# A change to a kernel

A Trainium2 kernel in raw Bass. Each change is traced through the code before it is run; then its result is given, and at the end why.

## The inputs

The reference program's inputs, by name, type and shape:

~~~text
L0_attn_x: float32 [8, 1024, 256]
L0_attn_w_qkva: float32 [768, 256]
L0_attn_gamma: float32 [256]
L0_ffn_router_w: float32 [256, 8]
L0_ffn_w0_kernel: float32 [8, 256, 1368]
L0_ffn_w1_kernel: float32 [8, 256, 1368]
L0_ffn_wo_kernel: float32 [8, 1368, 256]
~~~

## The kernel

This version passes the check below. Parts that the changes do not touch are left out, as marked.

~~~python
from contextlib import ExitStack
import numpy as np
import concourse.bass as bass
from concourse import mybir
F32 = mybir.dt.float32
F32R = mybir.dt.float32r
BF16 = mybir.dt.bfloat16
I32 = mybir.dt.int32
ALU = mybir.AluOpType
ACT = mybir.ActivationFunctionType
AXX = mybir.AxisListType.X
P = 128
# ... lines 13 to 32 left out
class Chain:
    def __init__(self, eng, sem, per):
        self.eng, self.sem, self.per = eng, sem, per
    def begin(self, turn, done=0):
        self.turn, self.n = turn, done
    def link(self, instruction):
        self.n += 1
        instruction.then_inc(self.sem, 1)
        wait(self.eng, self.sem, self.turn, self.per, self.n)
    def end(self):
        assert self.n == self.per, (self.n, self.per)
def lines(ap):
    return ap.rearrange("p (i q c) -> p q i c", q=4, c=4)
def build(nc, x_in, w_qkva, gamma_in, router_in, w0_in, w1_in, wo_in, out):
    G, S, D = x_in.shape
    E, _, H = w0_in.shape
    CAP = (2 * S // E + 3) // 4 * 4
    KD = D // P
    TILES = S // P
    HT = TILES // 2
    T = HT * P
    NCH = 3 * D // P
    HC = -(-H // P)
    SHORT = 8
# ... lines 57 to 62 stand in the diff
    PW = D // NB
    GT1, GT2, EX1, TOK, SRC = range(5)
    ESLOTS = G * CAP
    NSLOT = E * ESLOTS
    FT = ESLOTS // T
    FJ = T // P
    NTOK = G * S
    UCOL = 2 * KD * P
    WCOL = UCOL + D
    STAGES = 4
    XSLOTS = 3
    XG = TILES * D
    LEAD = 96
    AHEAD = 12
    assert (G, KD, TILES, FT, T, FJ) == (8, 2, 8, 4, 512, 4) and E * 16 <= P
    assert HF == P // 2 and 0 < HR and GATE_REST + HR <= P
    slots = nc.dram_tensor("slots", [NSLOT + 4 * S, REC], F32, kind="Internal").ap()
    x2_rows = [nc.dram_tensor(f"x2_rows{t}", [2 * S + 1, D], F32, kind="Internal").ap() for t in range(FT)]
    out_rows = out.rearrange("g s c -> (g s) c")
    with ExitStack() as ctx:
        def sb(name, shape, dt=F32):
            return ctx.enter_context(nc.sbuf_tensor(name, shape, dt))
        def sem(name):
            return ctx.enter_context(nc.semaphore(name))
        xring = sb("xring", [P, XSLOTS * XG])
        rows2 = sb("rows2", [P, 2, FJ, D])
        rows = sb("rows", [P, 2, TILES, D])
        sb("lead", [P, LEAD])
        xn = sb("xn", [P, HT, D])
        def ahead(name):
            sb(name + "_lead", [P, P - AHEAD - 4])
            tile = sb(name, [P, 2 * KD * T + 8], F32R)[:, 4:4 + 2 * KD * T]
            sb(name + "_tail", [P, AHEAD - 4])
            return tile.rearrange("p (b k t) -> p b k t", b=2, k=KD)
        xThi = ahead("xThi")
        xTlo = ahead("xTlo")
        wThi = sb("wThi", [P, KD, 3 * D], F32R)
        wTlo = sb("wTlo", [P, KD, 3 * D], F32R)
        sig = sb("sig", [P, KD, T])
        y = sb("y", [P, 2, KD, T])
        z = sb("z", [P, 2, KD, T])
        x2nT = sb("x2nT", [P, KD, T])
        whi = sb("whi", [P, HC, UCOL], F32R)
# ... lines 106 to 111 stand in the diff
        before = sb("before", [P, P], BF16)
        ones = sb("ones", [P, P], BF16)
        router = sb("router", [P, KD, E])
        gamma = sb("gamma", [P, KD])
        halves = sb("halves", [P, 2, HT])
        rank = sb("rank", [P, E])
        dump = sb("dump", [P, 2, 2 * TILES])
        tokid = sb("tokid", [P, TILES])
        expert_no = sb("expert_no", [P, 1])
        st1 = sb("st1", [P, 2, HT, 6])
        mv1 = sb("mv1", [P, 2, HT, 2])
        ve1 = sb("ve1", [P, 2, HT])
        sc1 = sb("sc1", [P, 2, 2, HT])
        nb1 = sb("nb1", [P, 2, 2, HT])
        st2 = sb("st2", [P, 2, HT, 6])
        mv2 = sb("mv2", [P, 2, HT, 2])
        ve2 = sb("ve2", [P, 2, HT])
        sc2 = sb("sc2", [P, 2, HT])
        nb2 = sb("nb2", [P, 2, HT])
        mx = sb("mx", [P, TILES])
# ... lines 132 to 145 left out
        part = sb("part", [P, FJ, D])
        gsel = sb("gsel", [P, 2, FJ])
        gslot = sb("gslot", [P, 2, FJ])
        records = sb("records", [P, RING, TILES, REC])
        slot_records = sb("slot_records", [P, FT, FJ, REC])
        fill = sb("fill", [P, 2, FJ, REC])
        zero = sb("zero", [P, D // P])
        wraw = rows[:, 0].rearrange("p j c -> p (j c)")[:, 0:NCH * D].rearrange("p (c d) -> p c d", c=NCH)
        ysb = xring[:, 0:2 * FJ * D].rearrange("p (b j c) -> p b j c", b=2, j=FJ)
        gel = sig
        hf = y[:, 0]
        value_low, value = y[0:HF, 1, 0, :], y[0:HF, 1, 1, :]
        def columns(hc):
            return P if hc != SHORT else HS
        def first_column(hc):
            return hc * P - (P - HS if hc > SHORT else 0)
# ... lines 162 to 164 left out
        pieces = rows[:, 0].rearrange("p j c -> p (j c)").rearrange("p (b j s c) -> p b j s c", b=2, j=FJ, s=NB)
        def moved(n):
            return 16 * NB * NB * ((n - FT) // 2 + 1)
        bank = [ctx.enter_context(nc.psum_tensor(f"bank{i}", [P, 512], F32)) for i in range(8)]
# ... lines 169 to 176 left out
        def in_drain(e, t):
            return e == 0 and t < 2
        KEPT = range(5, HC)
        SPARE = {5: 0, 6: 1, 7: 2}
        assert (HC, KEPT[-1], UCOL) == (11, 10, T)
        def final(e, t):
            return e == E - 1 and t == FT - 1
        def h_high(e, t, hc):
            if final(e, t) and hc in SPARE:
                return whi[:, SPARE[hc], :]
            return hhi[:, hc % 3, :]
        def h_low(e, t, hc):
            if final(e, t) and hc in SPARE:
                return wlo[:, SPARE[hc], :]
            return hlo[:, hc % 3, :]
# ... lines 192 to 194 left out
        def wq_part(w, n):
            return w[:, :, WQ_ORDER[n] * D:(WQ_ORDER[n] + 1) * D]
        def up_gate(e, t, hc):
            return bank[2] if (HC * t + hc) % 2 == 0 or in_drain(e, t) else bank[6]
        def up_value(e, t, hc):
            return bank[0] if e > 0 and (HC * t + hc) % 2 else bank[3]
        def y_half(e, t, j):
            if in_drain(e, t):
                return yb[j // 2][:, (j % 2) * D:(j % 2 + 1) * D]
            return yb[j][:, 0:D]
        def bank_user(e, t, hc):
            c = HC * t + hc
            return c - 1 if in_drain(e, t) or (e, t, hc) == (0, 2, 0) else c - 2
# ... lines 208 to 256 left out
        w_staged = [sem(f"w_staged{i}") for i in range(STAGES)]
        w_hi0 = sem("w_hi0")
        w_split0 = sem("w_split0")
        w_hi = sem("w_hi")
        w_split = sem("w_split")
        rows_loaded = [sem(f"rows_loaded{i}") for i in range(2)]
        rest_made = sem("rest_made")
# ... lines 264 to 277 left out
        h_lo = sem("h_lo")
        down = sem("down")
# ... lines 280 to 285 left out
        def xslot(g, h, j, n=1):
            at = (g.value % XSLOTS) * XG + (h * HT + j) * D
            return xring[:, bass.ds(at, n * D)]
# ... lines 289 to 296 left out
        def live(i, ahead):
            return 0 <= i.value + ahead < G
        def experts(eng, fn):
            for e in range(E):
                fn(e, e == E - 1)
        def weight_loads(sync, e, hc):
            n, at = columns(hc), first_column(hc)
            c = slice(at, at + n)
            s = hc % STAGES
            if hc == SHORT:
                order = "o (k p) h -> p (o k) h" if e == 0 else "o (p k) h -> p (o k) h"
                blocks = short_blocks(stage[:, s, 0:UCOL])
                for w, b, to, a, m in ((w0_in, 0, 0, 0, HF), (w1_in, 0, HF, HF, HR),
                                       (w0_in, 0, GATE_REST, HF, HR), (w1_in, KD, 0, 0, HF)):
                    sync.dma_start(blocks[:, b:b + KD, to:to + m],
                                   w[bass.ds(e, 1), :, at + a:at + a + m].rearrange(order, p=P)).then_inc(
                                       w_staged[s], 16)
            else:
                for k, w in enumerate((w0_in, w1_in)):
                    order = "o (k p) h -> p (o k) h" if e == 0 else "o (p k) h -> p (o k) h"
# ... lines 317 to 329 stand in the diff
        @block.sync
        def _(sync):
            def ring_half(g, h):
                at = (g.value % XSLOTS) * XG + h * HT * D
                return xring[:, bass.ds(at, HT * D)].rearrange("p (j c) -> p j c", j=HT)
            def load_x(g, h):
                if g.value >= XSLOTS:
                    wait(sync, x1_stored[h], g, 16, -16 * (XSLOTS - 1))
                    wait(sync, norm2, g, 2, -2 * XSLOTS + h + 1)
                wait(sync, x_loaded[h], g, 16, 0)
                sync.dma_start(
                    ring_half(g, h),
                    x_in[bass.ds(g.value, 1), h * T:(h + 1) * T, :].rearrange("o (j p) c -> p (o j) c", p=P),
                ).then_inc(x_loaded[h], 16)
            def store_x1(g, h):
                wait(sync, x1_done, g, 2, h + 1)
                wait(sync, x1_stored[h], g, 16, 0)
                sync.dma_start(
                    out[bass.ds(g.value, 1), h * T:(h + 1) * T, :].rearrange("o (j p) c -> p (o j) c", p=P),
                    ring_half(g, h),
                ).then_inc(x1_stored[h], 16)
            def first_weights(a, b):
                for hc in range(a, b):
                    sync.wait_ge(w_split0, chunk_before(hc) + 1)
                    weight_loads(sync, 0, hc)
            def store_x2(g, h):
                wait(sync, norm2, g, 2, h + 1)
                wait(sync, x2_stored[h], g, 16, 0)
                at = g.parity * S + h * T
                sync.dma_start(x2_rows[g.value // 2][at:at + T, :].rearrange("(j p) c -> p j c", p=P),
                               rows[:, g.parity, h * HT:(h + 1) * HT, :]).then_inc(x2_stored[h], 16)
            def empty_slots():
                tile_slots = slots[0:NSLOT, :].rearrange("(e t p j) c -> t p e (j c)", e=E, t=FT, j=FJ)
                for t in range(FT):
                    src = fill[:, t // 2, :, :].rearrange("p j c -> p (j c)")
                    sync.dma_start(tile_slots[t], src.unsqueeze(1).to_broadcast([P, E, FJ * REC])).then_inc(emptied, 16)
                    sync.dma_start(x2_rows[t][2 * S:2 * S + 1, :].rearrange("o (p c) -> p (o c)", p=P),
                                   zero[:, :]).then_inc(emptied, 16)
            def move_pieces(n):
                p = n % 2
                sync.wait_ge(rows_loaded[p], 16 * FJ * (n // 2 + 1))
# ... lines 371 to 385 left out
            for hc in range(STAGES):
# ... lines 387 to 397 left out
            def load_records(e, t):
# ... lines 399 to 404 left out
                src = slots[0:NSLOT, :].rearrange("(e s) c -> e s c", e=E)[bass.ds(e, 1), t * T:(t + 1) * T, :]
# ... lines 406 to 423 left out
            sync.wait_ge(w_split0, HC)
            def expert(e, last):
                for t in range(FT):
# ... lines 427 to 430 left out
                    if t == FT - 1 and not last:
                        for hc in range(HC):
                            sync.wait_ge(w_split, HC * e + HC + chunk_before(hc) + 1)
                            weight_loads(sync, e + 1, hc)
                            if hc == STAGES:
# ... lines 436 to 439 left out
            sync.wait_ge(added, 16 * FJ * FT * E)
        @block.gpsimd
        def _(pool):
# ... lines 443 to 456 left out
            pool.iota(fill[:, :, :, SRC].bitcast(I32), pattern=[[0, 2], [0, FJ]], base=2 * S, channel_multiplier=0)
# ... lines 458 to 460 left out
            pool.iota(fill[:, 0, :, TOK].bitcast(I32), pattern=[[1, FJ]], base=NTOK - T, channel_multiplier=FJ)
            pool.iota(fill[:, 1, :, TOK].bitcast(I32), pattern=[[1, FJ]], base=0,
                      channel_multiplier=FJ).then_inc(fill_made, 1)
# ... lines 464 to 487 left out
            def scatter(a, b):
                for n in range(a, b):
# ... lines 490 to 496 left out
                    for k in range(2):
                        pool.indirect_dma_start(
                            slots[:, :], bass.IndirectOffsetOnAxis(sloti[:, g.ring(RING), k, t:t + 1], 0),
                            records[:, g.ring(RING), t, :], None).then_inc(scattered[t // HT][g.parity], 16)
            def gather(e, t):
# ... lines 502 to 510 left out
                for j in range(FJ):
                    idx = slot_records[:, t, j, SRC:SRC + 1].bitcast(I32)
                    pool.indirect_dma_start(rows2[:, p, j, :], None, x2_rows[t][:, :],
                                            bass.IndirectOffsetOnAxis(idx, 0)).then_inc(rows_loaded[p], 16)
# ... lines 515 to 544 left out
            pool.wait_ge(rows_loaded[1], 16 * FJ)
# ... lines 546 to 550 left out
            def adds(e, t):
                for j in range(FJ):
                    pool.wait_ge(y_read, FT * FJ * e + FJ * t + j + 1 + FJ)
                    idx = slot_records[:, t, j, TOK:TOK + 1].bitcast(I32)
                    pool.indirect_dma_start(out_rows, bass.IndirectOffsetOnAxis(idx, 0),
                                            ysb[:, t % 2, j, :], None, compute_op=ALU.add).then_inc(added, 16)
                if not final(e, t):
                    pool.wait_ge(added, 16 * FJ * FT * e + 16 * FJ * (t + 1))
# ... lines 559 to 575 left out
        def _(act):
            act.sem_inc(y_read, FJ)
# ... lines 578 to 594 left out
            def split1(g, h):
                if g.value == 0:
                    act.wait_ge(consts_loaded, 32)
                wait(act, t1, g, 2, h + 1)
                for k in range(KD):
                    act.activation(xThi[:, h, k, :], tA[k][:, :], ACT.Copy, scale=gamma[:, k:k + 1]).then_inc(split_hi, 1)
            def normalise2(g, h):
                wait(act, fac2, g, 2, h + 1)
                wait(act, x2_stored[h], g, 16, -16)
                wait(act, t2, g, 2, h - 3)
                for j in range(HT):
                    last = act.activation(rows[:, g.parity, h * HT + j, :], xslot(g, h, j), ACT.Identity,
                                          bias=nb2[:, h, j:j + 1], scale=sc2[:, h, j:j + 1])
                last.then_inc(norm2, 1)
            def read_t2(g, h):
                wait(act, t2, g, 2, h + 1)
                wait(act, logits, g, 2, h)
                for k in range(KD):
                    act.activation(x2nT[:, k, :], tC[k][:, :], ACT.Copy).then_inc(x2nT_done, 1)
            def exponent(g):
                wait(act, shifted, g, 1, 1)
                act.activation(ex[:, :, :], dl[:, :, :], ACT.Exp).then_inc(exps, 1)
# ... lines 617 to 626 stand in the diff
                    act.activation(xThi[:, t % 2, k, :], tr[:, :], ACT.Copy).then_inc(fx_hi, 1)
                else:
                    act.wait_ge(turned, KD * FT * (e - 1) + KD * t + k + 1)
                    act.activation(xThi[:, t % 2, k, :], rowsT[:, k, :], ACT.Copy).then_inc(fx_hi, 1)
            def step(i):
                A, B, C, Dg = live(i, 1), live(i, 0), live(i, -1), live(i, -2)
                first = first_chunks.get(i.value, ())
                if i.value == -1:
                    normalise1(Turn(0), 0)
                    projection_weights(1)
                    split1(Turn(0), 0)
                    projection_weights(2)
                    normalise1(Turn(0), 1)
                    sigmoid(Turn(0), 0, 0)
                    first_weights(0)
                    return
                if B:
                    split1(i, 1)
                if B and i.value > 0:
                    sigmoid(i, 0, 0)
# ... lines 647 to 671 left out
                    normalise1(i.plus(1), 1)
                for hc in first:
                    first_weights(hc)
            pipeline(step)
            act.wait_ge(scan_done, 4 * G)
            def drain(t, hc):
                if (t, hc) == (0, 1):
                    exponent(before_last)
                if (t, hc) == (0, 7):
                    normalise2(last_group, 0)
                if (t, hc) == (0, 8):
                    read_t2(last_group, 0)
                if (t, hc) == (0, 9):
                    normalise2(last_group, 1)
                if (t, hc) == (0, 10):
                    read_t2(last_group, 1)
                if (t, hc) == (1, 1):
                    exponent(last_group)
            def next_weights(e, hc):
# ... lines 691 to 697 stand in the diff
                    for hc in range(HC):
                        n = columns(hc)
                        c = HC * t + hc
                        act.wait_ge(up0, HC * FT * e + c + 1)
                        if hc == SHORT:
                            act.activation(gel[0:HF, hc % 2, :], up_gate(e, t, hc)[0:HF, :], ACT.Gelu_apprx_tanh)
                            act.activation(gel[HF:n, hc % 2, :], up_gate(e, t, hc)[GATE_REST:GATE_REST + HR, :],
                                           ACT.Gelu_apprx_tanh).then_inc(gelu_done, 1)
                            act.wait_ge(up1, HC * FT * e + c + 1)
                            act.activation(value_low, up_value(e, t, hc)[HF:2 * HF, :], ACT.Copy).then_inc(low_copied, 1)
                        else:
                            act.activation(gel[0:n, hc % 2, :], up_gate(e, t, hc)[0:n, :],
                                           ACT.Gelu_apprx_tanh).then_inc(gelu_done, 1)
                        act.wait_ge(mul_done, HC * FT * e + c + 1 + FREE_MUL)
                        user = c - 3 if hc >= 3 else c - hc - HC + max(q for q in range(HC) if q % 3 == hc)
                        if final(e, t) and hc in KEPT:
# ... lines 714 to 719 stand in the diff
                        if e == 0:
                            drain(t, hc)
                        if fetch and hc >= 3:
                            next_weights(e, hc - 3)
                        if e > 0 and t == 0 and hc < 3:
                            next_weights(e - 1, HC - 3 + hc)
                    act.wait_ge(gate_done, FT * e + t + 1)
                    act.wait_ge(y_read, FJ * (FT * e + t + 1))
                    if final(e, t):
                        act.wait_ge(rows_free, FT * e + t + 1)
                    if (e, t) == (0, 0):
                        for h in range(2):
                            act.wait_ge(x1_stored[h], 16 * G)
                    for j in range(FJ):
                        if final(e, t):
                            act.wait_ge(final_rows, j + 1)
                        elif j == FJ - 1:
                            act.wait_ge(down, HC * FT * e + HC * (t + 1) + FREE_DOWN)
                        else:
                            filled = j // 2 * 2 + 2 if in_drain(e, t) else j + 1
                            act.wait_ge(rows_done, (FJ - 1) * (FT * e + t) + min(filled, FJ - 1))
                        if in_drain(e, t) or final(e, t):
                            if j == FJ // 2 and not final(e, t):
                                act.wait_ge(down, HC * FT * e + HC * (t + 1) + FREE_DOWN)
                            act.activation(ysb[:, t % 2, j, :], y_half(e, t, j), ACT.Copy,
                                           scale=gslot[:, t % 2, j:j + 1]).then_inc(y_read, 1)
                        else:
                            act.activation(part[:, j, :], yb[j][:, D:2 * D], ACT.Copy,
# ... lines 748 to 750 left out
        def _(dve):
            dve.sem_inc(w_split, HC)
# ... lines 753 to 756 left out
            MIN_VAR = LN_EPS * NORM_MIN ** 2 / D
# ... lines 758 to 771 left out
            def factors1(g):
                wait(dve, pow1, g, 1, 3)
                dve.scalar_tensor_tensor(out=nb1[:, g.parity], in0=mv1[:, :, :, 0], scalar=-1.0, in1=sc1[:, g.parity],
                                         op0=ALU.mult, op1=ALU.mult).then_inc(fac1, 1)
# ... lines 776 to 778 left out
            def factors_half(g, h):
                dve.wait_ge(pow1, 2 * g.value + h + 1)
                dve.scalar_tensor_tensor(out=nb1[:, g.parity, h, :], in0=mv1[:, h, :, 0], scalar=-1.0,
                                         in1=sc1[:, g.parity, h, :], op0=ALU.mult, op1=ALU.mult).then_inc(fac1, 1)
            def split1(g, h, k):
                wait(dve, split_hi, g, 4, 2 * h + k + 1)
                dve.scalar_tensor_tensor(out=xTlo[:, h, k, :], in0=tA[k][:, :], scalar=gamma[:, k:k + 1],
                                         in1=xThi[:, h, k, :].bitcast(F32), op0=ALU.mult,
                                         op1=ALU.subtract).then_inc(split_lo, 1)
            def scan(g, h, ch):
# ... lines 789 to 791 left out
                dve.tensor_tensor_scan(y[:, h, ch, :], sig[:, ch, :], pkv[:, :],
                                       0.0 if h == 0 else y[:, 0, ch, T - 1:T], ALU.mult, ALU.add).then_inc(scan_done, 1)
            def outputs(g, h, ch):
# ... lines 795 to 798 left out
                dve.tensor_tensor(z[:, h, ch, :], pq[:, :], y[:, h, ch, :], ALU.mult).then_inc(z_done, 1)
            def residual(g, h, m):
                wait(dve, back, g, 2, h + 1)
                at = xslot(g, h, 2 * m, 2)
                ins = dve.tensor_tensor(at, at, tC[m][:, :], ALU.add)
# ... lines 804 to 819 left out
            def factors2(g, h):
                wait(dve, pow2, g, 2, h + 1)
                dve.scalar_tensor_tensor(out=nb2[:, h, :], in0=mv2[:, h, :, 0], scalar=-1.0, in1=sc2[:, h, :],
                                         op0=ALU.mult, op1=ALU.mult).then_inc(fac2, 1)
# ... lines 824 to 833 left out
            def choice(g, n):
# ... lines 835 to 843 left out
                elif n == 1:
                    dve.tensor_tensor(dl[:, :, :], lg3, over_experts(mx[:, :]), ALU.subtract).then_inc(shifted, 1)
# ... lines 846 to 849 left out
                elif n == 4:
                    dve.tensor_tensor(raw[:, :, :], ex[:, :, :], over_experts(rs[:, :]), ALU.mult).then_inc(choose_chain, 1)
# ... lines 852 to 856 left out
                elif n in (7, 13):
                    dve.tensor_tensor(dl[:, :, :], eq[:, :, :], ranks, ALU.mult).then_inc(choose_chain, 1)
# ... lines 859 to 863 left out
                elif n == 10:
                    dve.scalar_tensor_tensor(out=flat(ex[:, :, :]), in0=flat(first_mask), scalar=0.0,
                                             in1=flat(raw[:, :, :]), op0=ALU.is_equal,
                                             op1=ALU.mult).then_inc(choose_chain, 1)
# ... lines 868 to 873 left out
            def placing(g, n):
# ... lines 875 to 879 left out
                elif n == 1:
                    dve.tensor_tensor(pos[:, 0, :, :], cum[:, 0, 0:TILES, :], first_mask, ALU.mult)
# ... lines 882 to 886 left out
                elif n == 3:
                    wait(dve, cum_read, g, 1, 1)
                    dve.tensor_tensor(pos[:, 1, :, :], pos[:, 1, :, :], second_mask, ALU.mult).then_inc(place_chain, 1)
# ... lines 890 to 893 left out
                elif n == 5:
# ... lines 895 to 897 left out
                    dve.scalar_tensor_tensor(out=row_gates, in0=psel[:, :, :], scalar=float(CAP), in1=gate[:, :, :],
                                             op0=ALU.is_lt, op1=ALU.mult).then_inc(place_chain, 1)
                elif n == 6:
                    dve.scalar_tensor_tensor(out=slotf[:, :, :], in0=top[:, :, :], scalar=-float(ESLOTS),
                                             in1=psel[:, :, :], op0=ALU.mult, op1=ALU.add).then_inc(place_chain, 1)
                elif n == 7:
                    wait(dve, place_chain, g, 7, 5)
                    dve.scalar_tensor_tensor(out=slotf[:, :, :].rearrange("p k t -> p (k t)"),
                                             in0=slotf[:, :, :].rearrange("p k t -> p (k t)"),
                                             scalar=float(E * ESLOTS + g.value * CAP), in1=dump[:, g.parity],
                                             op0=ALU.add, op1=ALU.subtract).then_inc(place_chain, 1)
                elif n == 8:
                    wait(dve, place_chain, g, 7, 6)
                    dve.scalar_tensor_tensor(out=slotf[:, :, :], in0=row_gates, scalar=0.0, in1=slotf[:, :, :],
                                             op0=ALU.not_equal, op1=ALU.mult).then_inc(place_chain, 1)
# ... lines 913 to 916 left out
                elif n == 10:
                    dve.tensor_scalar(row[:, :, EX1], top[:, 0, :], -1.0, float(E), ALU.mult, ALU.add)
# ... lines 919 to 921 left out
            def projection_weights(n):
# ... lines 923 to 928 left out
                dve.tensor_tensor(wq_part(wTlo, n), wq_raw(n), wq_part(wThi, n).bitcast(F32),
                                  ALU.subtract).then_inc(wq_lo, 1)
            def gates(e, t):
                dve.wait_ge(records_loaded[t], 16 * (e + 1))
                record = slot_records[:, t]
                dve.scalar_tensor_tensor(out=gsel[:, 0, :], in0=record[:, :, EX1], scalar=expert_no[:, :],
                                         in1=record[:, :, GT1], op0=ALU.is_equal, op1=ALU.mult)
                in_gate.begin(Turn(e), t)
                in_gate.link(dve.scalar_tensor_tensor(out=gsel[:, 1, :], in0=record[:, :, EX1],
                                                      scalar=expert_no[:, :], in1=record[:, :, GT2],
                                                      op0=ALU.not_equal, op1=ALU.mult))
                dve.tensor_tensor(gslot[:, t % 2, :], gsel[:, 0, :], gsel[:, 1, :], ALU.add).then_inc(gate_done, 1)
            def prepare(e, t, k):
                p = t % 2
                dve.wait_ge(fx_hi, KD * FT * e + KD * t + k + 1)
                dve.tensor_tensor(xTlo[:, p, k, :], tr[:, :] if e == 0 else rowsT[:, k, :],
                                  xThi[:, p, k, :].bitcast(F32), ALU.subtract).then_inc(fx_lo, 1)
            def turn_rows(e, t, k):
                n, p = FT * e + t, t % 2
# ... lines 948 to 953 stand in the diff
                                  ALU.subtract)
                if hc == SHORT:
                    high = short_blocks(whi[:, hc, :])[:, KD:2 * KD]
                    raw_value = short_blocks(stage[:, hc % STAGES, 0:UCOL])[:, KD:2 * KD]
                    dve.tensor_tensor(high[:, :, HF:2 * HF], raw_value[:, :, 0:HF], high[:, :, 0:HF].bitcast(F32),
                                      ALU.subtract)
# ... lines 960 to 967 stand in the diff
                variance_half(Turn(0), 0)
                factors_half(Turn(0), 0)
                projection_weights(0)
                statistics1(Turn(0), 1)
                spread1(Turn(0), 1)
                variance_half(Turn(0), 1)
                dve.wait_ge(consts_loaded, 32)
                for k in range(KD):
                    split1(Turn(0), 0, k)
                factors_half(Turn(0), 1)
                projection_weights(1)
                projection_weights(2)
                statistics1(Turn(1), 0)
                spread1(Turn(1), 0)
                variance_half(Turn(1), 0)
            def step(i):
                S, A, B, C, Dg = (live(i, n) for n in (2, 1, 0, -1, -2))
                first, ahead, back1, back2 = i.plus(2), i.plus(1), i.plus(-1), i.plus(-2)
                if C:
# ... lines 987 to 1124 left out
                    place(before_last, 0, 4)
                if (t, hc) == (0, 10):
                    place(before_last, 4, 12)
                if (t, hc) == (1, 0):
                    choose(last_group, 0, 2)
                if (t, hc) == (1, 2):
                    choose(last_group, 2, 9)
                if (t, hc) == (1, 3):
                    choose(last_group, 9, 16)
                if (t, hc) == (1, 5):
                    place(last_group, 0, 4)
                if (t, hc) == (1, 6):
                    place(last_group, 4, 12)
            def rows_out(e, t):
                dve.wait_ge(rows_free, FT * e + t + 1)
                for j in range(FJ):
                    dve.wait_ge(part_done, FJ * (FT * e + t - 2) + j + 1)
                    dve.scalar_tensor_tensor(out=ysb[:, t % 2, j, :], in0=y_half(e, t, j),
                                             scalar=gslot[:, t % 2, j:j + 1], in1=part[:, j, :],
                                             op0=ALU.mult, op1=ALU.add).then_inc(y_read, 1)
# ... lines 1145 to 1152 stand in the diff
                    for hc in range(HC):
                        n = columns(hc)
# ... lines 1155 to 1162 stand in the diff
                            dve.tensor_tensor(value, up_value(e, t, hc)[0:HF, :], value_low,
                                              ALU.add).then_inc(value_made, 1)
                            dve.wait_ge(value_made, FT * e + t + 1)
                            dve.tensor_tensor(hf[0:HF, hc % 2, :], value, gel[0:HF, hc % 2, :],
                                              ALU.mult).then_inc(mul_done, 1)
                        else:
# ... lines 1169 to 1176 stand in the diff
                            turn_rows(*divmod(FT * e + t + 1, FT), TURN.index(hc))
                        if hc == PREPARE[0] and t < FT - 1:
                            gates(e, t + 1)
                        elif hc == PREPARE[0] and not last:
                            in_gate.begin(Turn(e), FT)
                            in_gate.link(dve.tensor_scalar(expert_no[:, :], expert_no[:, :], 1.0, None, ALU.add))
                            gates(e + 1, 0)
                        if hc in PREPARE and (t < FT - 1 or not last):
                            prepare(*(e, t + 1) if t < FT - 1 else (e + 1, 0), PREPARE.index(hc))
                        if fetch and hc >= 3:
                            next_weights(e, hc - 3)
                        if e > 0 and t == 0 and hc < 3:
                            next_weights(e - 1, HC - 3 + hc)
                    if not (in_drain(e, t) or final(e, t)):
                        rows_out(e, t)
            experts(dve, expert)
        @block.tensor
        def _(pe):
            pe.sem_inc(down, FREE_DOWN)
            pe.wait_ge(consts_made, 1)
            PARTS = ((0, 0), (0, 1), (1, 0))
            PROJECTED = ((0, 0), (1, 0), (0, 1))
            def third(g, h, ch, part):
                n = 2 * h + ch
                if (g.value, n) == (0, 0):
                    pe.wait_ge(wq_lo, ("kv", "a", "q").index(part) + 1)
                if (g.value, n, part) == (0, 0, "kv"):
# ... lines 1204 to 1209 left out
                if part == "a":
                    wait(pe, sig_done, g, 4, n)
                    project(pa, 2, h, ch).then_inc(a_done, 1)
                elif part == "kv":
# ... lines 1214 to 1218 left out
            def project(dst, which, h, ch, parts=(0, 3)):
                cols = slice((which * KD + ch) * P, (which * KD + ch + 1) * P)
                for m in range(*parts):
                    wp, xp = PROJECTED[m]
                    for k in range(KD):
                        last = pe.matmul(lines(dst[:, :]), (wThi, wTlo)[wp][:, k, cols],
                                         lines((xThi, xTlo)[xp][:, h, k, :]),
# ... lines 1226 to 1239 left out
            def transpose_back(g, h):
# ... lines 1241 to 1245 left out
                for j in range(HT):
                    for k in range(KD):
                        at = (j % 2) * D + k * P
                        last = pe.transpose(tC[j // 2][:, at:at + P], z[:, h, k, j * P:(j + 1) * P], ident[:, :])
# ... lines 1250 to 1260 left out
            def route(g, h):
# ... lines 1262 to 1265 left out
                for j in range(HT):
                    for k in range(KD):
                        at = (h * HT + j) * E
                        last = pe.matmul(lg[:, at:at + E], x2nT[:, k, j * P:(j + 1) * P], router[:, k, :],
                                         start=k == 0, stop=k == KD - 1)
                last.then_inc(logits, 1)
            def count(g):
                wait(pe, masks, g, 1, 1)
                pe.matmul(cum, before[:, :], mask[:, :, :, :], start=True, stop=False)
                for t in range(TILES):
                    rest = TILES - t
                    last = pe.matmul(cum[:, :, t + 1:TILES + 1, :], ones[:, :],
                                     mask[:, :, t:t + 1, :].to_broadcast([P, 2, rest, E]),
# ... lines 1279 to 1287 left out
            def prepare(e, t, k):
# ... lines 1289 to 1291 left out
                if k == 0:
                    pe.wait_ge(rows_loaded[p], 16 * FJ * (t // 2 + 1))
                else:
                    pe.wait_ge(fx_lo, KD * FT * e + KD * t + k)
                for j in range(FJ):
# ... lines 1297 to 1363 left out
            pe.wait_ge(w_split0, HC)
            def up_chunk(e, t, hc):
                c = HC * t + hc
                if t == 0:
                    pe.wait_ge(w_split, HC * e + hc + 1)
# ... lines 1369 to 1371 left out
                if user in range(SHORT, HC * FT, HC):
                    pe.wait_ge(rest_made, FT * e + user // HC + 1)
# ... lines 1374 to 1379 left out
                n = P if hc != SHORT else GATE_REST + HR
                for m, (wp, xp) in enumerate(PARTS):
                    for k in range(KD):
                        at = k * P
                        last = pe.matmul(lines(up_gate(e, t, hc)[0:n, :]), (whi, wlo)[wp][:, hc, at:at + n],
                                         lines((xThi, xTlo)[xp][:, t % 2, k, :]),
                                         start=m == 0 and k == 0, stop=m == 2 and k == KD - 1)
                last.then_inc(up0, 1)
                if (e, t, hc) == (0, 0, 0):
                    pe.wait_ge(scan_done, 4 * G)
                else:
                    pe.wait_ge(mul_done, HC * FT * e + c + FREE_MUL - (1 if e > 1 or (e, c > 1) == (1, True) else 0))
                if hc == SHORT:
                    for xp, n in ((0, 2 * HF), (1, HF)):
                        for k in range(KD):
                            at = (KD + k) * P
                            last = pe.matmul(lines(up_value(e, t, hc)[0:n, :]), whi[:, hc, at:at + n],
                                             lines((xThi, xTlo)[xp][:, t % 2, k, :]),
                                             start=xp == 0 and k == 0, stop=xp == 1 and k == KD - 1,
                                             skip_group_check=True)
                    last.then_inc(up1, 1)
                    return
                for m, (wp, xp) in enumerate(PARTS):
                    for k in range(KD):
                        at = (KD + k) * P
                        last = pe.matmul(lines(up_value(e, t, hc)[:, :]), (whi, wlo)[wp][:, hc, at:at + P],
# ... lines 1406 to 1412 stand in the diff
                if in_drain(e, t) or final(e, t):
                    pe.matmul(lines(y_half(e, t, j)), high, lines(wo[0:n, hc, 0, :]),
                              start=hc == 0 and (final(e, t) or j % 2 == 0), stop=False, skip_group_check=True)
                    pe.matmul(lines(y_half(e, t, j)), high, lines(wo[0:n, hc, 1, :]),
                              start=False, stop=False, skip_group_check=True)
                else:
                    pe.matmul(lines(yb[j][:, :]), high, lines(wo[0:n, hc, :, :].rearrange("p s c -> p (s c)")),
                              start=hc == 0, stop=end, skip_group_check=True)
                return pe.matmul(lines(y_half(e, t, j)), low, lines(wo[0:n, hc, 0, :]),
                                 start=False, stop=end, skip_group_check=True)
            def down_chunk(e, t, hc):
                pe.wait_ge(h_lo, HC * FT * e + HC * t + hc + 1)
                if hc == 0:
                    pe.wait_ge(y_read, FT * FJ * e + FJ * t + FJ)
                if (e, t, hc) == (0, 0, 0):
# ... lines 1428 to 1433 stand in the diff
                        last.then_inc(rows_done, 1)
                last.then_inc(down, 1)
            def down_rows():
                e, t = E - 1, FT - 1
                done = HC * FT * e + HC * t
                pe.wait_ge(h_lo, done + HC - 1)
                for j, chunks in ((0, KEPT[:-1]), (1, KEPT[:2])):
                    for hc in chunks:
                        down_block(e, t, hc, j)
                pe.wait_ge(h_lo, done + HC)
                for j, chunks in enumerate((KEPT[-1:], KEPT[2:], KEPT, KEPT)):
                    for hc in chunks:
                        last = down_block(e, t, hc, j)
                    last.then_inc(final_rows, 1)
            def expert(e, last):
                for t in range(FT):
                    for hc in range(HC):
                        up_chunk(e, t, hc)
                        if hc in PREPARE and (t < FT - 1 or not last):
                            prepare(*(e, t + 1) if t < FT - 1 else (e + 1, 0), PREPARE.index(hc))
                        if e == 0:
                            drain(t, hc)
                        if hc >= 2 and not (final(e, t) and hc - 2 in KEPT):
                            down_chunk(e, t, hc - 2)
                    if final(e, t):
# ... lines 1459 to 1481 left out
~~~

## The check

Each version is built for the chip and then run in the instruction-level simulator with its race detector on. The run must end, and the outputs must be finite and agree with the reference within bounds. A version can fail by a data race, a semaphore race, a deadlock, NaN or inf, wrong values, a read of memory that it has not written, or a refusal by the build. The simulator fills memory that was never written with NaN and refuses most reads of bytes that still belong to an earlier tile.

## Change 1, to the kernel above

~~~diff
--- before.py
+++ after.py
@@ -57,6 +57,7 @@
     HS = H - (HC - 1) * P
     HF, HR = HS // 32 * 32, HS % 32
     GATE_REST = HF + 32
+    LOW, REST = HF, HF + 32
     REC = 8
     RING = 4
     NB = P // 32
@@ -106,6 +107,8 @@
         wlo = sb("wlo", [P, HC, UCOL], F32R)
         wo = sb("wo", [P, HC, 2, D], F32R)
         stage = sb("stage", [P, STAGES, WCOL])
+        wo_rest = sb("wo_rest", [P, D], F32R)
+        h_rest = sb("h_rest", [P, P], F32R)
         hhi = sb("hhi", [P, 3, T], F32R)
         hlo = sb("hlo", [P, 3, T], F32R)
         ident = sb("ident", [P, P])
@@ -317,13 +320,15 @@
                     src = w[bass.ds(e, 1), :, c].rearrange(order, p=P)
                     dst = stage[:, s, k * KD * P:(k + 1) * KD * P].rearrange("p (k h) -> p k h", k=KD)[:, :, 0:n]
                     sync.dma_start(dst, src).then_inc(w_staged[s], 16)
-            sync.dma_start(stage[0:n, s, 2 * KD * P:WCOL],
-                           wo_in[bass.ds(e, 1), c, :].rearrange("o h m -> h (o m)")).then_inc(w_staged[s], 16)
+            for to, a, m in ((0, 0, HF), (LOW, 0, 32), (REST, HF, HR)) if hc == SHORT else ((0, 0, n),):
+                sync.dma_start(stage[to:to + m, s, UCOL:WCOL],
+                               wo_in[bass.ds(e, 1), at + a:at + a + m, :].rearrange("o h m -> h (o m)")).then_inc(
+                                   w_staged[s], 16)
         first_chunks = {-1: (0,), 0: (1, 2), 1: (3, 4), 2: (5, 6), 3: (7,), 4: (8,), 5: (9,), 6: (10,)}
         assert HC == 11
         def staged(eng, e, hc):
             s = hc % STAGES
-            loads = [5 if c == SHORT else 3 for c in range(s, HC, STAGES)]
+            loads = [7 if c == SHORT else 3 for c in range(s, HC, STAGES)]
             eng.wait_ge(w_staged[s], 16 * (sum(loads) * e + sum(loads[:hc // STAGES + 1])))
         def chunk_before(hc):
             return hc - STAGES if hc >= STAGES else max(c for c in range(HC) if c % STAGES == hc) - HC
@@ -617,10 +622,18 @@
             def projection_weights(n):
                 act.wait_ge(wq_t, n + 1)
                 act.activation(wq_part(wThi, n), wq_raw(n), ACT.Copy).then_inc(wq_hi, 1)
+            def high_out_weights(hc):
+                raw_out = stage[:, hc % STAGES, UCOL:WCOL]
+                if hc != SHORT:
+                    return act.activation(wo[:, hc, 0, :], raw_out, ACT.Copy)
+                n = REST + HR
+                act.activation(wo[0:n, hc, 0, :], raw_out[0:n, :], ACT.Copy)
+                act.activation(wo[LOW:REST, hc, 1, :], raw_out[32:HF, :], ACT.Copy)
+                return act.activation(wo[REST:n, hc, 1, :], raw_out[REST:n, :], ACT.Copy)
             def first_weights(hc):
                 staged(act, 0, hc)
                 act.activation(whi[:, hc, :], stage[:, hc % STAGES, 0:UCOL], ACT.Copy)
-                act.activation(wo[:, hc, 0, :], stage[:, hc % STAGES, UCOL:WCOL], ACT.Copy).then_inc(w_hi0, 1)
+                high_out_weights(hc).then_inc(w_hi0, 1)
             def prepare(e, t, k):
                 if e == 0:
                     act.wait_ge(ft, KD * t + k + 1)
@@ -691,7 +704,7 @@
                 staged(act, e + 1, hc)
                 act.wait_ge(down, HC * FT * e + HC * (FT - 1) + hc + 1 + FREE_DOWN)
                 act.activation(whi[:, hc, :], stage[:, hc % STAGES, 0:UCOL], ACT.Copy)
-                act.activation(wo[:, hc, 0, :], stage[:, hc % STAGES, UCOL:WCOL], ACT.Copy).then_inc(w_hi, 1)
+                high_out_weights(hc).then_inc(w_hi, 1)
             def expert(e, last):
                 for t in range(FT):
                     fetch = t == FT - 1 and not last
@@ -714,6 +727,12 @@
                             user = c - 6
                         if not (final(e, t) and hc in SPARE):
                             act.wait_ge(down, HC * FT * e + user + 1 + FREE_DOWN)
+                        if hc == SHORT:
+                            for j in range(FJ):
+                                act.activation(h_rest[32 * j:32 * j + HR, :],
+                                               hf[REST:REST + HR, hc % 2, j * P:(j + 1) * P], ACT.Copy)
+                            act.activation(h_low(e, t, hc)[0:HF, :], hf[0:HF, hc % 2, :], ACT.Copy)
+                            n = REST + HR
                         act.activation(h_high(e, t, hc)[0:n, :], hf[0:n, hc % 2, :], ACT.Copy).then_inc(h_hi, 1)
                         if hc in PREPARE and (t < FT - 1 or not last):
                             prepare(*(e, t + 1) if t < FT - 1 else (e + 1, 0), PREPARE.index(hc))
@@ -948,6 +967,14 @@
                 dve.wait_ge(pieces_moved[p], moved(n))
                 blocks = pieces[:, p].rearrange("p j s c -> p (j s c)").rearrange("p (n i k) -> p k n i", i=32, k=KD)
                 dve.transpose(rowsT[:, k, :].rearrange("p (n i) -> p n i", i=32), blocks[:, k]).then_inc(turned, 1)
+            def low_out_weights(hc):
+                raw_out, high = stage[:, hc % STAGES, UCOL:WCOL], wo[:, hc, 0, :].bitcast(F32)
+                if hc != SHORT:
+                    return dve.tensor_tensor(wo[:, hc, 1, :], raw_out, high, ALU.subtract)
+                rest = slice(REST, REST + HR)
+                for j in range(FJ):
+                    dve.tensor_tensor(wo_rest[32 * j:32 * j + HR, :], raw_out[rest, :], high[rest, :], ALU.subtract)
+                return dve.tensor_tensor(wo[0:HF, hc, 1, :], raw_out[0:HF, :], high[0:HF, :], ALU.subtract)
             def low_weights(hc):
                 n = UCOL if hc != SHORT else KD * P
                 dve.tensor_tensor(wlo[:, hc, 0:n], stage[:, hc % STAGES, 0:n], whi[:, hc, 0:n].bitcast(F32),
@@ -960,8 +987,7 @@
             def first_weights(hc):
                 dve.wait_ge(w_hi0, hc + 1)
                 low_weights(hc)
-                dve.tensor_tensor(wo[:, hc, 1, :], stage[:, hc % STAGES, UCOL:WCOL], wo[:, hc, 0, :].bitcast(F32),
-                                   ALU.subtract).then_inc(w_split0, 1)
+                low_out_weights(hc).then_inc(w_split0, 1)
             def first_steps():
                 statistics1(Turn(0), 0)
                 spread1(Turn(0), 0)
@@ -1145,8 +1171,7 @@
             def next_weights(e, hc):
                 dve.wait_ge(w_hi, HC * e + hc + 1)
                 low_weights(hc)
-                dve.tensor_tensor(wo[:, hc, 1, :], stage[:, hc % STAGES, UCOL:WCOL], wo[:, hc, 0, :].bitcast(F32),
-                                  ALU.subtract).then_inc(w_split, 1)
+                low_out_weights(hc).then_inc(w_split, 1)
             def expert(e, last):
                 for t in range(FT):
                     fetch = t == FT - 1 and not last
@@ -1155,8 +1180,8 @@
                         c = HC * t + hc
                         dve.wait_ge(gelu_done, HC * FT * e + c + 1)
                         if hc == SHORT:
-                            dve.tensor_tensor(hf[HF:n, hc % 2, :], up_gate(e, t, hc)[HF:n, :], gel[HF:n, hc % 2, :],
-                                              ALU.mult).then_inc(rest_made, 1)
+                            dve.tensor_tensor(hf[REST:REST + HR, hc % 2, :], up_gate(e, t, hc)[HF:n, :],
+                                              gel[HF:n, hc % 2, :], ALU.mult).then_inc(rest_made, 1)
                         dve.wait_ge(up1, HC * FT * e + c + 1)
                         if hc == SHORT:
                             dve.wait_ge(low_copied, FT * e + t + 1)
@@ -1169,8 +1194,16 @@
                             dve.tensor_tensor(hf[0:n, hc % 2, :], up_value(e, t, hc)[0:n, :], gel[0:n, hc % 2, :],
                                               ALU.mult).then_inc(mul_done, 1)
                         dve.wait_ge(h_hi, HC * FT * e + c + 1)
-                        dve.tensor_tensor(h_low(e, t, hc)[0:n, :], hf[0:n, hc % 2, :], h_high(e, t, hc)[0:n, :].bitcast(F32),
-                                          ALU.subtract).then_inc(h_lo, 1)
+                        high, low = h_high(e, t, hc), h_low(e, t, hc)
+                        if hc == SHORT:
+                            for to, a, m in ((low[LOW:REST], 32, 32), (low[REST:REST + HR], REST, HR),
+                                             (high[LOW:REST], 0, 32)):
+                                last = dve.tensor_tensor(to, hf[a:a + m, hc % 2, :], high[a:a + m].bitcast(F32),
+                                                         ALU.subtract)
+                            last.then_inc(h_lo, 1)
+                        else:
+                            dve.tensor_tensor(low[0:n, :], hf[0:n, hc % 2, :], high[0:n, :].bitcast(F32),
+                                              ALU.subtract).then_inc(h_lo, 1)
                         if e == 0:
                             drain(t, hc)
                         if hc in TURN and FT <= FT * e + t + 1 < E * FT:
@@ -1406,7 +1439,20 @@
                                          lines((xThi, xTlo)[xp][:, t % 2, k, :]),
                                          start=m == 0 and k == 0, stop=m == 2 and k == KD - 1)
                 last.then_inc(up1, 1)
+            def down_rest(e, t, j):
+                rest = slice(32 * j, 32 * j + HR)
+                return pe.matmul(lines(y_half(e, t, j)), h_rest[rest, :], lines(wo_rest[rest, :]), start=False,
+                                 stop=False, skip_group_check=True)
+            def down_short(e, t, j):
+                n = REST + HR
+                for h, part in ((h_high, 0), (h_low, 1)):
+                    last = pe.matmul(lines(y_half(e, t, j)), h(e, t, SHORT)[0:n, j * P:(j + 1) * P],
+                                     lines(wo[0:n, SHORT, part, :]), start=False, stop=False, skip_group_check=True)
+                return last
             def down_block(e, t, hc, j):
+                if hc == SHORT:
+                    down_short(e, t, j)
+                    return down_rest(e, t, j)
                 n = columns(hc)
                 high, low = (h(e, t, hc)[0:n, j * P:(j + 1) * P] for h in (h_high, h_low))
                 end = hc == HC - 1
@@ -1428,6 +1474,13 @@
                     pe.wait_ge(z_done, 4 * G)
                 if (e, t, hc) == (0, 2, 0):
                     pe.wait_ge(cum_read, G)
+                if hc == SHORT and not in_drain(e, t):
+                    for j in range(FJ):
+                        down_short(e, t, j)
+                    for j in range(FJ):
+                        last = down_rest(e, t, j)
+                    last.then_inc(down, 1)
+                    return
                 for j in range(FJ):
                     last = down_block(e, t, hc, j)
                     if hc == HC - 1 and j < FJ - 1:
~~~

### Trace

1. Hunks in order.
   - Constants: `LOW, REST = HF, HF + 32`. The asserts give HF = 64 and 0 < HR ≤ 32, so LOW = 64 and REST = 96.
   - New SBUF: `wo_rest` [128, 256] and `h_rest` [128, 128], both F32R.
   - `weight_loads`: for SHORT (hc 8) the output weights arrive in three DMAs; `loads` goes from 5 to 7.
   - ACT `high_out_weights` writes `wo[.., 0]` and parts of `wo[.., 1]`, in `first_weights` and `next_weights`.
   - ACT chunk 8: `h_rest` ×4, `h_low[0:64]`, and `h_high` over n = 96+HR rows.
   - DVE `low_out_weights` writes `wo_rest` and `wo[0:64, 8, 1]`.
   - DVE chunk 8: the rest product moves to `hf[REST:REST+HR]`; three subtracts before `h_lo`.
   - PE: `down_rest`, `down_short`, and an early return in `down_chunk`.

2. Load counts. SHORT issues 4 blocked loads of w0/w1 plus 3 of wo, which is 7. Other chunks issue 2+1 = 3; `((0, 0, n),)` is a one-entry tuple. For s = 0 the chunks are 0, 4, 8: loads [3, 3, 7]. Chunk 8 of expert 0 waits for 16·13 = 208, and expert 1 chunk 0 for 16·(13+3) = 256. All increments match, and a stage is reloaded only after `w_split0`/`w_split` of `chunk_before(hc)`, so a later load cannot fill an earlier count.

3. Contents of the stage for SHORT. Rows 0:64 hold wo rows 0..63, rows 64:96 hold wo rows 0..31, rows 96:96+HR hold wo rows 64..64+HR−1 (`at` = 1024, no shift since hc is not above SHORT). `raw_out[0:n]` with n = 96+HR is therefore fully written.

4. Products, checked row by row.
   - `wo[.., 0]`: high(0..63), high(0..31), high(rest). `wo[.., 1]`: low(0..63) in rows 0:64, high(32..63) in 64:96, high(rest) from 96.
   - `h_high`: high h(0..63), then low h(0..31) written by DVE, then high rest.
   - `h_low`: high h(0..63) by ACT, low h(32..63), low rest.
   - First matmul: high·high for 0..63, low·high for 0..31, high·high for the rest. Second: high·low for 0..63, low·high for 32..63, low·high for the rest. `down_rest` adds high rest · low rest.
   
   The same three terms as before appear once each for every row.

5. Is stale data read? ACT copies `hf[0:n, 0, :]`, and rows 64:96 are no longer written in chunk 8. Chunk 6 (hc%2 = 0, 128 columns) wrote `hf[0:128, 0]` earlier in the same tile, so the bytes are finite. The resulting `high[64:96]` is then overwritten by the third DVE subtract, after `dve.wait_ge(h_hi, ...)`. PE reads only after `h_lo`, attached to that third subtract.

6. Subtract order on DVE. Outputs low[64:96], low[96:96+HR], high[64:96]; inputs high[32:64], high[96:], high[0:32]. No output is a later input, so no same-engine read-after-write needs a semaphore. The `wo_rest` and `wo[0:64,8,1]` writes read only `raw_out` and `wo[.., 0]`, finished by ACT before `w_hi0`/`w_hi`.

7. Start quadrants. The Trainium skill's VectorE page warns of two SBUF inputs that start in different quadrants. Pairs here start at 32/32, 96/96, 0/0; `raw_out`/`high` at 96/96 and 0/0. The rest product reads PSUM 64 and SBUF 64 and writes at 96; only the output moves. Spans starting at 32 or 96 stay within 32 rows.

8. Is `h_rest` overwritten while PE reads it? It is a single buffer. Before writing it for chunk c, ACT waits for `down` of user c−3, hc 5 of the same tile; in the final tile c−6, hc 2. PE finishes the previous tile's chunk 8 before that, and matmuls complete in program order. The `h_low[0:64]` copy uses hlo[2], last used by chunk 5 (chunk 2 in the final tile, since 5 is spare): the same wait covers it. DVE's earlier write of hlo[2] is ordered through `h_lo` to PE and `down` to ACT.

9. New `h_rest` data reaching PE: ACT's last copy carries `h_hi`, DVE waits for it, then `h_lo`; PE waits at `h_lo` c+1. In `down_rows` the first wait, done+10, covers chunk 8.

10. `hf` reuse: DVE writes slot 0 again at chunk 10, after waiting for `h_hi` of chunk 8, which follows all six ACT reads. The rest write at chunk 8 follows the `h_hi` wait of chunk 7, hence ACT's copy of chunk 6. ACT reads rest after `mul_done`, later on DVE than the rest product.

11. `wo_rest` is also single. DVE rewrites it after `w_hi`, which ACT raises after `down` of (e, 3, 8). In the early-return path `last` is `down_rest(3)`, so that count includes all readers. New readers wait for `w_split`, or `w_split0` for expert 0.

12. PSUM. Can the four `down_rest` row tiles (rows 32j) collide? In ordinary tiles they go to yb[0..3], one bank each. The Trainium skill warns of different row tiles in one bank; that is avoided here. In drain tiles two j share a bank, but a `down_short` over rows 0:96+HR lies between the two rest matmuls and shares the row groups of both. Base 96 is a listed row position. Every flag is start=False: hc 0 opened the group and hc 10 still closes it. The right half of yb[j] simply misses chunk 8, whose terms all went left, and `part` still adds the halves.

13. `rows_done` is raised only at hc 10, which the early return skips past harmlessly. `down` still gets one increment per chunk.

14. Space: 1536 B more per partition. Listed tensors, with E = 8: the large ones through `ones` 201088, small ones 1172, `part` 4096, records and fill 1792, giving 208148; with the new ones 209684. The limit is near 208 KiB, about 212,800, leaving about 3,100. Lines 132–145 are left out; the routing tensors visible by use (dl, ex, eq, raw, pos, mask, sloti, the [P,2,8] ones, rs) come to about 2336 at their apparent shapes. It fits narrowly, though the exact total cannot be formed.

15. Weighing: no fault was found. The riskiest access is the DVE overwrite of `high[LOW:REST]` after ACT's copy, closed by `dve.wait_ge(h_hi, ...)` and `last.then_inc(h_lo, 1)`. Remaining doubts are the SBUF total and the row tiles sharing banks in drain tiles. The forecast is a pass.

Verdict before the run: it passes the check (chance of passing: 82 in 100).

### Result

The version failed with a data race.

~~~text
PsumBankConflict: PSUM bank conflict (core 0): PE WRITE(bank4) and the earlier PE WRITE(bank4) both use PSUM bank 4, partitions 0-31, and nothing orders them: the earlier instruction is PE instruction #1410 and engine PE is only synchronized with PE instructions through #1367. PSUM collision: two Tensor Engine matmuls from different row tiles (stationary operands at SBUF partitions 0 and 32, tiling mode 32x128) write the same PSUM bank quadrant (partitions 0-127 and 0-127) without ordering. The PE array runs different row tiles of one tiling mode concurrently; on trn2 this is NRT error 1004 (PSUM_COLLISION) at 4 or more fp32 columns per matmul and silently wrong sums at 1-2 columns.
Prior Instruction I-11642 :  PE Matmult out=[dt.float32@bank4_set:[[512, 128], [4, 4], [16, 16], [1, 4]]] in=[dt.float32r@wo_rest_set:[[256, 24], [4, 4], [16, 16], [1, 4]], dt.float32r@h_rest_set:[[128, 24], [1, 128]]] start_tensor_calc=False stop_tensor_calc=False tile_size=(32, 128) tile_position=(0, 0) 
Current Instruction I-11645 :  PE Matmult out=[dt.float32@bank4_set+256:[[512, 128], [4, 4], [16, 16], [1, 4]]] in=[dt.float32r@wo_rest_set+8192:[[256, 24], [4, 4], [16, 16], [1, 4]], dt.float32r@h_rest_set+4096:[[128, 24], [1, 128]]] start_tensor_calc=False stop_tensor_calc=False tile_size=(32, 128) tile_position=(32, 0) 
~~~

## Trying a fix

The message names two writes of bank 4: I-11642 at offset 0, position (0, 0), and I-11645 at +256, position (32, 0). Their offsets in `h_rest`, 0 and 4096 = 32·128, identify `down_rest` for j = 0 and 1. In a drain tile `y_half` gives both one bank, `yb[j // 2]`, and `slice(32 * j, 32 * j + HR)` gives them different row tiles. Step 12 trusted the two `down_short` matmuls between them, but the detector has PE synchronized only through #1367, before the earlier write #1410. The same slip repeats for j = 2 and 3. Rests sharing a bank need one row tile, or a wait or an explicit drain between them. `h_high` and `wo_rest` both hold the needed rows at REST, for every j; elsewhere, final tile included, each j has its own bank.

~~~diff
--- before.py
+++ after.py
@@ -1442,5 +1442,9 @@
             def down_rest(e, t, j):
                 rest = slice(32 * j, 32 * j + HR)
-                return pe.matmul(lines(y_half(e, t, j)), h_rest[rest, :], lines(wo_rest[rest, :]), start=False,
+                high = h_rest[rest, :]
+                if in_drain(e, t):
+                    rest = slice(REST, REST + HR)
+                    high = h_high(e, t, SHORT)[rest, j * P:(j + 1) * P]
+                return pe.matmul(lines(y_half(e, t, j)), high, lines(wo_rest[rest, :]), start=False,
                                  stop=False, skip_group_check=True)
             def down_short(e, t, j):
~~~

In both drain tiles all rest matmuls now use row tile 96, so none shares a bank with another row tile. The DVE overwrite stops at REST, so `h_high` still holds the high rest; `h_lo` precedes the read, and `down` after j = 3 covers reuse. Later tiles change row tile only after the `y_read` wait at hc 0. No count or space changes. A pass is likely; a second fault hidden behind the first is the main risk. Chance of passing: 84 in 100.

The patched version deadlocked.

~~~text
DeadlockException: Deadlock detected!
simulate(): machine quiescent with 41 timeline(s) still parked — deadlock:
  core 0 I-12471: parked on DeviceAcquire { device: Engine { engine: PE, component: WAIT_STAGE }, role: OTHER, parts: DeviceParts { mask: 65535, mode: 0 } }
  core 0 I-12471: parked on SemWait { wait: SyncWait { sync_type: semaphore, id: 182, ant_name: Some("mul_done"), wait_mode: sem_ge_imm, wait_value: Some(44), wait_reg: None }, receive_overhead_ns: 29 }
  core 0 I-12472: parked on DeviceAcquire { device: Engine { engine: PE, component: WAIT_STAGE }, role: OTHER, parts: DeviceParts { mask: 65535, mode: 0 } }
  core 0 I-12473: parked on DeviceAcquire { device: Engine { engine: PE, component: WAIT_STAGE }, role: OTHER, parts: DeviceParts { mask: 65535, mode: 0 } }
[cut]
~~~

### A second try, on top of the first

The PSUM conflict no longer shows; a fault it hid stops the run. PE's I-12471 waits for `mul_done` 44; the list is cut, so DVE's own wait is not shown. In DVE's `expert(e, last)`, the change's loop for SHORT assigns `last = dve.tensor_tensor(...)` and so overwrites the flag. From chunk 8 of expert 0's tile 0 on, `last` is an instruction, likely truthy. At t = 3, `fetch` is then false and `gates(e + 1, 0)`, `prepare` and `next_weights` are skipped. `w_split` keeps its initial 11; SP needs 12 before loading chunk 4. ACT, with its own intact flag, reaches `staged(act, 1, 4)` and cannot pass, so later `gelu_done` and `mul_done` counts stop. The subtract needs another name; ACT's `expert` and the PE helpers overwrite no flag.

~~~diff
--- before.py
+++ after.py
@@ -1199,7 +1199,7 @@
                             for to, a, m in ((low[LOW:REST], 32, 32), (low[REST:REST + HR], REST, HR),
                                              (high[LOW:REST], 0, 32)):
-                                last = dve.tensor_tensor(to, hf[a:a + m, hc % 2, :], high[a:a + m].bitcast(F32),
+                                done = dve.tensor_tensor(to, hf[a:a + m, hc % 2, :], high[a:a + m].bitcast(F32),
                                                          ALU.subtract)
-                            last.then_inc(h_lo, 1)
+                            done.then_inc(h_lo, 1)
                         else:
                             dve.tensor_tensor(low[0:n, :], hf[0:n, hc % 2, :], high[0:n, :].bitcast(F32),
~~~

With `last` left alone, DVE fetches and splits the next expert's weights, prepares its first tile and raises `w_split` and `fx_lo` as in the passing kernel. `h_lo` still rises once, after the third subtract. No new instruction, count or space comes in. Experts from 1 on and the final tile now run for the first time; the traced waits on `wo_rest` and `h_rest` appear to cover them, so a pass is likely. Chance of passing: 88 in 100.

The patched version passed the check.

Both patches together pass; the second was not tested alone, and the patched version was not run on a chip. They cure both faults and keep the change. Drain tiles give up separate row tiles, and their `h_rest` copies go unread. The second cause states "ACT, with its own intact flag, reaches `staged(act, 1, 4)`" too firmly: whether ACT first stops in `prepare`, which waits for `turned`, rests on left-out lines. The second try also says that DVE "fetches" the next expert's weights: SP loads them and ACT copies the high parts, and DVE only splits off the low parts.

## Why change 1 failed

The PSUM page of the Trainium skill decides it: different row tiles may not access one bank at the same time, and software must synchronise them. Disjoint columns do not help. Before the change, each `down_block` operand started at partition 0, so there was one row tile.

The second fault comes from a Python rule: an assignment rebinds a parameter for the rest of the call.

Whether the first fault harms a chip is unclear. The message gives error 1004 or wrong sums for such row tiles, but matmuls start and complete in program order. Whether the full-height matmuls between keep these two apart was not run.

The trace in hindsight. Step 12 met the first fault and closed it wrongly: "a `down_short` over rows 0:96+HR lies between the two rest matmuls and shares the row groups of both". That this separates them was assumed; the rule asks for synchronisation. Step 15 named the shared banks as a doubt and still forecast a pass.

Steps 6 and 15 missed the second fault. Step 6 checked the operands of the three subtracts, but not the name that took their result, although `expert(e, last)` and `fetch = t == FT - 1 and not last` are both printed. The first run stopped before expert 0's last tile, where the flag is first needed. Step 14's listed 201088 bytes recount correctly.

To carry over. When small-K matmuls are spread over row tiles, list the PSUM bank of each row tile in every variant of the output mapping, and let different row tiles of one tiling mode write one bank and quadrant only with a wait or an explicit drain between them; the check did not accept an interposed full-height matmul as one. When a change assigns a name inside a function, check that no later line of the call still needs the value that the name held.
